# A change to a kernel

A Trainium2 kernel in Tile. Each change is traced through the code before it is run; then its result is given, and at the end why.

## The inputs

From the reference program:

~~~python
kernel_name = 'mk_conv_attn_hybrid_d2_conv_nchw128_a59702'
def setup_inputs(seed: int = 0):
    np.random.seed(seed)
    _w = jnp.asarray
    def _rec_inputs():
        import jax
        import jax.numpy as jnp
        _gk = jax.random.key(seed)
        x = -0.0006537 + 1.001 * jax.random.normal(jax.random.fold_in(_gk, 1), (8, 128, 48, 48), jnp.float32)
        return x
    x = _rec_inputs()
    def _L0_conv_setup():
        import jax, jax.numpy as jnp
        import numpy as np
        EMB = 16
        def _pos_table(side_len, d=EMB):
            pe = np.array([[p / np.power(10000.0, 2 * (j // 2) / d) for j in range(d)] if p != 0 else np.zeros(d) for p in range(side_len)])
            pe[1:, 0::2] = np.sin(pe[1:, 0::2])
            pe[1:, 1::2] = np.cos(pe[1:, 1::2])
            return jnp.asarray(pe, dtype=jnp.float32)
        def _pos_embeddings(side_len, d=EMB):
            t = _pos_table(side_len, d).reshape(d, side_len)
            px = jnp.broadcast_to(t[:, :, None], (d, side_len, side_len))
            py = jnp.broadcast_to(t[:, None, :], (d, side_len, side_len))
            return jnp.concatenate([px, py], axis=0)
        key = jax.random.key(seed)
        ks = jax.random.split(key, 7)
        B, C, S = (8, 128, 48)
        K = V = 128
        Cin = C + 2 * EMB
        sc = 0.02
        return {'x': jax.random.normal(ks[0], (B, C, S, S), dtype=jnp.float32), 'Wq': jax.random.normal(ks[1], (K, Cin), dtype=jnp.float32) * sc, 'bq': jax.random.normal(ks[2], (K,), dtype=jnp.float32) * sc, 'Wk': jax.random.normal(ks[3], (K, Cin), dtype=jnp.float32) * sc, 'bk': jax.random.normal(ks[4], (K,), dtype=jnp.float32) * sc, 'Wv': jax.random.normal(ks[5], (V, Cin), dtype=jnp.float32) * sc, 'bv': jax.random.normal(ks[6], (V,), dtype=jnp.float32) * sc}
    _L0_conv_all = _L0_conv_setup()
    _L0_conv_in = {k: v for k, v in _L0_conv_all.items() if k in ('Wq', 'bq', 'Wk', 'bk', 'Wv', 'bv', )}
    del _L0_conv_all
    def _L1_attn_setup():
        import jax, jax.numpy as jnp
        import numpy as np
        TEMPERATURE = 1.0
        key = jax.random.key(seed)
        x = jax.random.normal(key, (4, 4096, 128), dtype=jnp.float32)
        return {'x': x}
    _L1_attn_all = _L1_attn_setup()
    _L1_attn_in = {k: v for k, v in _L1_attn_all.items() if k in ()}
    del _L1_attn_all
    def _L1_ffn_setup():
        import jax, jax.numpy as jnp
        import numpy as np
        BN_EPS = 1e-05
        key = jax.random.key(seed)
        k1, k2, k3 = jax.random.split(key, 3)
        B, T, I, H = (64, 2048, 128, 128)
        x = jax.random.normal(k1, (B, T, I), dtype=jnp.float32)
        W = jax.random.normal(k2, (H, I), dtype=jnp.float32) * (1.0 / np.sqrt(I))
        V = jnp.linalg.qr(jax.random.normal(k3, (H, H), dtype=jnp.float32))[0]
        gamma = jnp.ones((H,), dtype=jnp.float32)
        beta = jnp.zeros((H,), dtype=jnp.float32)
        return {'x': x, 'W': W, 'V': V, 'gamma': gamma, 'beta': beta}
    _L1_ffn_all = _L1_ffn_setup()
    _L1_ffn_in = {k: v for k, v in _L1_ffn_all.items() if k in ('W', 'V', 'gamma', 'beta', )}
    del _L1_ffn_all
    return {
        "x": x,
        "L0_conv_Wq": _L0_conv_in["Wq"],
        "L0_conv_bq": _L0_conv_in["bq"],
        "L0_conv_Wk": _L0_conv_in["Wk"],
        "L0_conv_bk": _L0_conv_in["bk"],
        "L0_conv_Wv": _L0_conv_in["Wv"],
        "L0_conv_bv": _L0_conv_in["bv"],
        "L1_ffn_W": _L1_ffn_in["W"],
        "L1_ffn_V": _L1_ffn_in["V"],
        "L1_ffn_gamma": _L1_ffn_in["gamma"],
        "L1_ffn_beta": _L1_ffn_in["beta"],
    }
~~~

## The kernel

This version passes the check below. Parts that the changes do not touch are left out, as marked.

~~~python
import math
from collections import deque
from contextlib import ExitStack
from functools import partial
import numpy as np
import concourse.bass as bass
import concourse.tile as tile
from concourse import mybir
from concourse.bass import ds, ts
from concourse.masks import make_identity
from concourse._compat import with_exitstack
F32 = mybir.dt.float32
# ... lines 13 to 16 left out
DRAM = bass.MemoryType.DRAM
EMB = 16
NPE = 2 * EMB
GROUPS = 32
MASKED = -10000.0
SEGS = 96
SEG_GROUPS = 3
# ... lines 24 to 37 left out
    py = np.broadcast_to(t[:, None, :], (EMB, side, side))
    ones = np.ones((1, side, side), np.float32)
    return np.ascontiguousarray(np.concatenate([px, py, ones], axis=0).reshape(NPE + 1, side * side))
def position_parts(side):
    rows = position_rows(side)
    parts = np.zeros((NPE + 1, 2, side), np.float32)
# ... lines 44 to 47 left out
def general_path(ctx: ExitStack, tc: tile.TileContext, x, wq, bq, wk, bk, wv, bv, w_ffn, v_ffn, gamma, beta, pe, out):
    nc = tc.nc
    B, C, H, W = x.shape
    N = H * W
    P = 128
    assert C == P and N % P == 0
    NB = N // P
    CH = 512
    QC = 384
    NQ = N // QC
# ... lines 58 to 61 left out
    dpool = ctx.enter_context(tc.tile_pool(name="dram", bufs=1, space=DRAM))
    xs = cpool.tile([P, N, B], F32, tag="xs", name="xs")
    t2_d = dpool.tile([P, B, N], F32, tag="t2_d", name="t2_d")
# ... lines 65 to 83 left out
    with ExitStack() as actx:
        apool = actx.enter_context(tc.tile_pool(name="aconst", bufs=1))
# ... lines 86 to 90 left out
        work = actx.enter_context(tc.tile_pool(name="work", bufs=2))
        small = actx.enter_context(tc.tile_pool(name="small", bufs=3))
# ... lines 93 to 95 left out
        def psum_s(name):
            return ps_s.tile([P, CH], F32, tag="s", name=name)
# ... lines 98 to 134 left out
        wpT = apool.tile([NPE + 1, 3, P], F32, tag="wpT", name="wpT")
# ... lines 136 to 152 left out
        def pop(n=1):
            for _ in range(n):
                if pend:
                    pend.popleft()()
# ... lines 157 to 211 left out
        def causal_attention(b, q, k, vT):
# ... lines 213 to 215 left out
            done = [0]
# ... lines 217 to 246 left out
            def attend(i, ps, cs):
# ... lines 248 to 262 left out
                before = None
                for j in range(len(ch)):
# ... lines 265 to 268 left out
                    before = (j, pT)
# ... lines 270 to 277 left out
                on = work.tile([P, P], F32, tag="on", name=f"on_{b}_{i}")
# ... lines 279 to 290 left out
                    st = small.tile([P, 6], F32, tag="st", name=f"st_{b}_{i}")
# ... lines 292 to 305 left out
            before = None
            for i in range(NB):
# ... lines 308 to 313 left out
                before = (i, *exponentials(i, ss, nm))
# ... lines 315 to 319 left out
        def full_attention(b, xhT, xh, done):
            xt = xbuf[b]
            LAG = 2
            def tail(j, o, acc):
                c = {}
                cols = ts(j, QC)
                def residual():
# ... lines 327 to 331 left out
                    t2 = work.tile([P, QC], F32, tag="t2", name=f"t2_{b}_{j}")
# ... lines 333 to 338 left out
                        nc.tensor.transpose(tp[:, ts(g, P)], c["t2"][:, ts(g, P)], ident)
# ... lines 340 to 396 left out
        pop(len(pend))
    LS = N // SEGS
    TS = 8 * LS
    TZ = CH // B
    with ExitStack() as rctx:
        rc = rctx.enter_context(tc.tile_pool(name="rconst", bufs=1))
# ... lines 403 to 406 left out
        def load_t2(j):
            t2buf[j] = rp.tile([P, B, TS], F32, tag="t2r", name=f"t2r_{j}")
            nc.sync.dma_start(t2buf[j], t2_d[:, :, ts(j, TS)])
        load_t2(0)
        load_t2(1)
        mv = rc.tile([P, 2], F32, tag="bn_mv", name="bn_mv")
        nc.vector.bn_aggr(mv, stats)
        a = rc.tile([P, 1], F32, tag="bn_a", name="bn_a")
        rsqrt(rc, a, mv[:, 1:2], 1e-5, "bn")
        nc.vector.tensor_mul(a, a, gb[:, 0:1])
        c = rc.tile([P, 1], F32, tag="bn_c", name="bn_c")
        nc.vector.tensor_mul(c, mv[:, 0:1], a)
        nc.vector.tensor_sub(c, gb[:, 1:2], c)
        wa = rc.tile([P, P], F32, tag="wa", name="wa")
# ... lines 421 to 424 left out
        waT = rc.tile([P, P], F32, tag="waT", name="waT")
        nc.vector.tensor_copy(waT, pw[:, 0:P])
        crow = rc.tile([1, P], F32, tag="crow", name="crow")
        nc.vector.tensor_copy(crow, pw[0:1, P : 2 * P])
        orow = rc.tile([1, CH], F32, tag="orow", name="orow")
        nc.vector.memset(orow, 1.0)
        def inputs(j):
            z = ps_z.tile([P, TZ, B], F32, tag="z", name=f"z_{j}")
            nc.tensor.matmul(z, waT, xs[:, ts(j, TZ), :], start=True, stop=False)
            nc.tensor.matmul(z, crow, orow, start=False, stop=True)
            return z
        y0 = rc.tile([P, B], F32, tag="y0", name="y0")
# ... lines 437 to 439 left out
        for t in range(N):
            j, s = divmod(t, TZ)
            if s == 0:
                z = z_next
            if s == TZ // 2 and (j + 1) * TZ < N:
                z_next = inputs(j + 1)
            jj, ss = divmod(t, TS)
            if ss == 0:
                y = rp.tile([P, TS, B], F32, tag="y", name=f"y_{jj}")
                if (jj + 2) * TS < N:
# ... lines 450 to 453 left out
            if ss == TS - 1:
                o = rp.tile([P, LS, B, TS // LS], F32, tag="res", name=f"res_{jj}")
                nc.vector.tensor_add(
                    o, y.rearrange("p (s l) b -> p l b s", l=LS), t2buf.pop(jj).rearrange("p b (s l) -> p l b s", l=LS)
                )
                g, s0 = divmod(jj * TS // LS, SEGS // SEG_GROUPS)
                for l in range(LS):
                    nc.sync.dma_start(out[g, :, l, :, s0 : s0 + TS // LS], o[:, l])
class Chain:
    def __init__(self, steps, at):
        self.steps, self.at, self.done = deque(steps), at, 0
class Stream:
    HOP = 0.15
    def __init__(self):
        self.now, self.chains = 0.0, []
        self.free = {"DVE": 0.0, "ACT": 0.0, "POOL": 0.0}
    def spend(self, cost, ready=0.0):
        self.now = max(self.now, ready) + cost
        return self.now
    def then(self, at, ops):
        for engine, us in ops:
            if engine:
                at = max(at + self.HOP, self.free[engine]) + us
                self.free[engine] = at
            else:
                at += us
        return at + self.HOP
    def add(self, steps, after=0.0):
        chain = Chain(steps, self.now + after)
        self.chains.append(chain)
        return chain
    def run(self, chain):
        work, cost, ops = chain.steps.popleft()
        chain.done += 1
        if not chain.steps:
            self.chains.remove(chain)
        end = self.spend(cost, chain.at) if cost else max(self.now, chain.at)
        chain.at = self.then(end, ops)
        work()
    def tick(self):
        for _ in range(2):
            ready = [c for c in self.chains if c.at <= self.now]
            if not ready:
                return
            self.run(ready[0])
# ... lines 499 to 508 stand in the diff
        self.now = max(self.now, chain.at)
@with_exitstack
def fast_path(ctx: ExitStack, tc: tile.TileContext, x, pe, w_ffn, out, x_tok, w_qkv, w_pos, pe_rc, v_t, gamma_beta, flag):
    nc = tc.nc
    B, C, H, W = x.shape
    N = H * W
    P = 128
    assert C == P and N % P == 0
    NB = N // P
    CH = 512
    QC = 384
    NQ = N // QC
    QB = QC // P
    SCALE = 1.0 / math.sqrt(P)
    US = 4 / 2400.0
    x_v = x.rearrange("b c h w -> b c (h w)")
    cpool = ctx.enter_context(tc.tile_pool(name="const", bufs=1))
    dpool = ctx.enter_context(tc.tile_pool(name="dram", bufs=1, space=DRAM))
    LS = N // SEGS
    SG = SEGS // SEG_GROUPS
    SJ = QC // LS
    wx = cpool.tile([P, LS, B, SEGS], F32, tag="wx", name="wx")
# ... lines 531 to 536 stand in the diff
    ident = cpool.tile([P, P], F32, tag="ident", name="ident")
    make_identity(nc, ident)
    ones = cpool.tile([P, 1], F32, tag="ones", name="ones")
    nc.gpsimd.memset(ones, 1.0)
    mhalf = cpool.tile([P, QB], F32, tag="mhalf", name="mhalf")
    nc.gpsimd.memset(mhalf, -0.5)
    stats = cpool.tile([P, B * NQ, 6], F32, tag="stats", name="stats")
# ... lines 544 to 553 left out
    with ExitStack() as actx:
        apool = actx.enter_context(tc.tile_pool(name="aconst", bufs=1))
        big = actx.enter_context(tc.tile_pool(name="big", bufs=1))
        t1p = actx.enter_context(tc.tile_pool(name="t1p", bufs=NQ))
        pp = actx.enter_context(tc.tile_pool(name="pp", bufs=6))
        pbp = actx.enter_context(tc.tile_pool(name="pbp", bufs=2))
        tpool = actx.enter_context(tc.tile_pool(name="tpool", bufs=2))
        gpool = actx.enter_context(tc.tile_pool(name="gpool", bufs=3))
        qp = actx.enter_context(tc.tile_pool(name="qp", bufs=4))
        work = actx.enter_context(tc.tile_pool(name="work", bufs=2))
        work1 = actx.enter_context(tc.tile_pool(name="work1", bufs=1))
        small = actx.enter_context(tc.tile_pool(name="small", bufs=3))
        small2 = actx.enter_context(tc.tile_pool(name="small2", bufs=2))
# ... lines 567 to 569 left out
        def psum_s(name):
            return ps_s.tile([P, CH], F32, tag="s", name=name)
# ... lines 572 to 574 left out
        def chunk_tile(tag, name, holder=None, steps=0, bufs=2):
            if holder is not None:
                before = holders.setdefault(tag, deque([({}, 0)] * bufs))
                old, n = before.popleft()
                before.append((holder, steps))
                if "chain" in old:
                    st.advance(old["chain"], n)
            return (work if bufs == 2 else work1).tile([P, QC], F32, tag=tag, name=name)
# ... lines 583 to 585 left out
        def load_x(b, pieces=2):
            xbuf[b] = big.tile([P, N], F32, tag="x", name=f"x_{b}")
            for h in range(pieces):
                nc.sync.dma_start(xbuf[b][:, ts(h, N // pieces)], x_v[b, :, ts(h, N // pieces)])
# ... lines 590 to 601 left out
        nc.gpsimd.memset(triu, 1.0)
        nc.gpsimd.affine_select(
            out=triu, in_=triu, compare_op=ALU.is_ge, fill=0.0, base=0, pattern=[[1, P]], channel_multiplier=-1
        )
        shift = apool.tile([P, 1], F32, tag="shift", name="shift")
        nc.gpsimd.memset(shift, LN_SHIFT)
        wT = apool.tile([P, 3, P], F32, tag="wT", name="wT")
        pe_sb = [gpool.tile([P, N // 2], F32, tag="g", name=f"pe_{h}") for h in range(2)]
        wpT = tpool.tile([P, N // 2], F32, tag="t", name="wpT")[:, : 3 * P].rearrange("p (j c) -> p j c", j=3)
        SIDE = pe_rc.shape[-1]
        rcs = gpool.tile([P, N // 2], F32, tag="g", name="rcs")
        rc_sb = rcs[:, : 2 * SIDE]
        nc.scalar.dma_start(wpT[: NPE + 1], w_pos)
        nc.scalar.dma_start(rc_sb[: NPE + 1, :], pe_rc.rearrange("k i s -> k (i s)"))
        nc.sync.dma_start(wT, w_qkv)
        for h in range(2):
            nc.sync.dma_start(pe_sb[h][: NPE + 1, :], pe[:, ts(h, N // 2)])
        nc.sync.dma_start(w1, w_ffn)
        nc.sync.dma_start(vT_f, v_t)
        nc.sync.dma_start(gb, gamma_beta)
        def ffn_centred():
            s = small.tile([P, 1], F32, tag="gn_d", name="w_sum")
            nc.vector.tensor_reduce(s, w1, AX.X, ALU.add)
            nc.vector.tensor_scalar_mul(s, s, 1.0 / P)
            nc.vector.tensor_scalar(w1, w1, s, None, ALU.subtract)
        def ffn_turned():
# ... lines 628 to 630 left out
        same = apool.tile([P, R, SQ], F32, tag="same", name="same")
# ... lines 632 to 636 left out
        mine = apool.tile([P, NQ - 1, R, QB], F32, tag="mine", name="mine")
        nc.gpsimd.memset(mine, 1.0)
        nc.gpsimd.affine_select(
            out=mine, in_=mine, compare_op=ALU.is_ge, fill=0.0, base=0, pattern=[[0, NQ - 1], [-SQ, R], [0, QB]], channel_multiplier=1
        )
        nc.gpsimd.affine_select(
            out=mine, in_=mine, compare_op=ALU.is_ge, fill=0.0, base=SQ - 1, pattern=[[0, NQ - 1], [SQ, R], [0, QB]], channel_multiplier=-1
# ... lines 644 to 649 left out
        st = Stream()
        order = ExitStack()
        order.enter_context(tc.manual_schedule())
        EARLY = 3
        norm_of = {}
        def group_norm(b):
            xt = xbuf[b]
            c = {}
            def part1():
                gs = small2.tile([P, NQ, 6], F32, tag="gn_st", name=f"gn_st_{b}")
                for j in range(NQ):
# ... lines 661 to 664 left out
            def part2():
# ... lines 666 to 673 left out
                nc.vector.scalar_tensor_tensor(e, d, d, mv[:, 1:2], ALU.mult, ALU.add)
                c["mg"], c["e"] = mg, e
            def part3():
                tp = psum_t(f"gn_v_{b}")
                nc.tensor.matmul(tp[:, 0:1], grp, c["e"], start=True, stop=True)
                rs = small2.tile([P, 1], F32, tag="gn_rs", name=f"gn_rs_{b}")
# ... lines 680 to 687 stand in the diff
            ps = psum_s("pb_rc")
            for j in range(2):
                nc.tensor.matmul(
                    ps[:, ts(j, 2 * SIDE)], wpT[: NPE + 1, j, :], rc_sb[: NPE + 1, :], start=True, stop=True
                )
            nc.scalar.copy(rcs[:, 2 * SIDE : 6 * SIDE], ps[:, : 4 * SIDE])
# ... lines 694 to 700 stand in the diff
                k = QC // SIDE
                nc.gpsimd.tensor_add(
                    made[n][:, j, :].rearrange("p (i s) -> p i s", s=SIDE),
                    rc[:, j, ts(n, k)].unsqueeze(2).to_broadcast([P, k, SIDE]),
                    rc[:, j, SIDE:].unsqueeze(1).to_broadcast([P, k, SIDE]),
                )
            else:
                pe_c = pe_sb[n // (NQ // 2)][: NPE + 1, ts(n % (NQ // 2), QC)]
                ps = psum_s(f"pb_{n}_{j}")
                for m in range(0, QC, P):
                    nc.tensor.matmul(ps[:, ds(m, P)], pe_c[:, ds(m, P)], wpT[: NPE + 1, j, :], start=True, stop=True)
                nc.scalar.copy(made[n][:, j, :], ps[:, :QC])
            parts[n] += 1
            if parts[n] == 3:
# ... lines 715 to 735 stand in the diff
                    largest[b] = small2.tile([P, 2, NQ], F32, tag="largest", name=f"largest_{b}")
                mg, rs = norm_of[b]
                c["xn"] = chunk_tile("xn", f"xn_{b}_{n}", c, 4)
                nc.vector.tensor_scalar(c["xn"], xbuf[b][:, cols], mg, rs, ALU.subtract, ALU.mult)
            def part(j):
                def f():
                    xn = c["xn"]
                    ps = psum_s(f"pj_{b}_{n}_{j}")
# ... lines 744 to 748 left out
                    z = chunk_tile("z", f"z_{b}_{n}_{j}")
                    nc.vector.tensor_add(z, ps[:, :QC], c["pb"][:, j, :])
                    if j == 0:
                        queries[b, n] = qp.tile([P, QC], F32, tag="q", name=f"q_{b}_{n}")
                    dst = (queries[b, n], keys[b][:, cols], vals[b][:, cols])[j]
# ... lines 754 to 759 stand in the diff
                        if n == NQ - 1 and b + 1 < B:
                            st.add([(partial(load_x, b + 1), 0.0, [])], 5.0)
                return f
            def extremes():
                for i in range(2):
# ... lines 765 to 771 stand in the diff
            nc.vector.tensor_reduce(qk, largest[b], AX.X, ALU.max)
            nc.vector.tensor_mul(bound[:, b : b + 1], qk[:, 0:1], qk[:, 1:2])
        def moments(y, name, tag):
            mv = small.tile([P, QB, 2], F32, tag=f"mv_{tag}", name=f"mv_{name}")
            for g in range(QB):
# ... lines 777 to 794 left out
        def turned_back(src, name):
            tp = psum_t(name)
            out_ap = tp[:, :QC].rearrange("p (a g r) -> p g a r", a=R, g=QB)
            for g in range(QB):
                nc.tensor.transpose(out_ap[:, g], src[:, ts(g, P)], ident)
            return tp
        def turn_result(o, name, holder, blocks_first):
            ot = chunk_tile("o", f"ot_{name}", holder, 1)
# ... lines 803 to 809 left out
        def token_major(holder, ot, name, tag, steps):
            d = dpool.tile([P, QC], F32, tag=f"o_{tag}", name=f"o_d_{name}")
            def store():
                nc.sync.dma_start(d, ot)
            def load():
                holder["o"] = to = chunk_tile(tag, f"to_{name}", holder, steps, bufs=1)
# ... lines 816 to 818 left out
            return [(store, 0.0, [("", 5.0)]), (load, 0.0, [("", 5.0)])]
# ... lines 820 to 826 left out
        class Causal:
# ... lines 828 to 830 left out
            def items():
                chunks = []
                for j in range(NQ):
                    others, own = list(range(QB * j)), list(range(QB * j, QB * (j + 1)))
                    chunks.append(others[:QB] + own + others[QB:])
                return listed(chunks)
            @staticmethod
            def offset(j, m):
                return max(0, m - QB * j) * P
# ... lines 840 to 852 stand in the diff
                nc.tensor.matmul(s[:, off:QC], keys[b][:, ts(m, P)], queries[b, j][:, off:], start=True, stop=True)
                p = pp.tile([P, QC], F32, tag="p", name=f"p_{b}_{j}_{m}")
                nc.scalar.activation(p[:, off:], s[:, off:QC], AF.Exp, scale=SCALE)
                ops = [("ACT", 0.16 + (QC - off) * 0.00085)]
                if m >= QB * j:
                    nc.gpsimd.tensor_mul(p[:, off : off + P], p[:, off : off + P], triu)
                    ops.append(("POOL", 0.5))
                return p, st.then(st.spend((QC - off) * US), ops)
            def product(self, j, m, o, p, ready, first, last):
                b, off = self.b, self.offset(j, m)
                nc.tensor.matmul(o[:, off:QC], vals[b][:, ts(m, P)], p[:, off:], start=first, stop=last)
                st.spend((QC - off) * US, ready)
# ... lines 865 to 867 left out
                if self.sums[j][1] is None:
                    self.whose[j] = {}
                    a = chunk_tile("acc", f"acc_{b}_{j}", self.whose[j], 2 if CAUSAL_FAR and j < NQ - 1 else 1)
# ... lines 871 to 877 left out
                st.then(ready, [("DVE", 0.15 + (QC - off) * 0.00105)])
            def after(self, j, o):
                b = self.b
                cols = ts(j, QC)
                acc = self.sums.pop(j)[1]
                c = self.whose.pop(j)
                far = CAUSAL_FAR and j < NQ - 1
                if far:
                    ot = turn_result(o, f"c_{b}_{j}", c, False)
                    at = st.then(st.now, [("DVE", 0.57)])
                    through = token_major(c, ot, f"c_{b}_{j}", "toc", 5)
                else:
                    o_sb = chunk_tile("o", f"oc_{b}_{j}", c, 3)
                    nc.scalar.copy(by_block(o_sb), o[:, :QC].rearrange("p (a g r) -> p a g r", a=R, g=QB))
                    at = st.then(st.now, [("ACT", 0.5)])
# ... lines 893 to 895 left out
                def turn():
                    ta = chunk_tile("ta", f"ta_{b}_{j}", bufs=1)
                    nc.vector.transpose(ta, acc)
                    c["parts"] = small.tile([P, R * QB], F32, tag="parts", name=f"parts_{b}_{j}")
                    nc.vector.tensor_reduce(c["parts"], ta.rearrange("p (k c) -> p k c", c=SQ), AX.X, ALU.add)
                def sums():
                    tp = psum_t(f"dn_{b}_{j}")
                    k = R * QB
                    nc.tensor.matmul(tp[:, :k], same.rearrange("p a c -> p (a c)"), c["parts"], start=True, stop=True)
# ... lines 905 to 907 left out
                    nc.vector.tensor_reduce(ri, own.rearrange("p a g -> p g a"), AX.X, ALU.add)
                    nc.vector.reciprocal(ri, ri)
                    c["ri"] = ri
                def residual():
                    to = None if far else transposed(o_sb, f"oc_t_{b}_{j}")
                    for g in range(QB):
# ... lines 914 to 916 left out
                        nc.vector.scalar_tensor_tensor(
                            yg, block_of(c["o"], g) if far else to[:, ts(g, P)], c["ri"][:, g : g + 1], yg, ALU.mult, ALU.add
# ... lines 919 to 923 left out
                def normed():
                    if j == 0:
                        x_hat[b] = (
                            big.tile([P, NB, P], F32, tag="xhT", name=f"xhT_{b}"), big.tile([P, N], F32, tag="xh", name=f"xh_{b}")
# ... lines 928 to 930 left out
                def back():
                    tp = transposed(c["y"], f"tb_{b}_{j}")
                    nc.scalar.copy(x_hat[b][1][:, cols], tp[:, :QC])
                c["chain"] = normed_chunks[b, j] = st.add([
                    *through[:1],
                    (turn, 0.0, [("DVE", 1.05)]),
                    *through[1:],
                    (sums, 0.15, [("DVE", 0.55)]),
                    (residual, 0.0 if far else 0.35, [("DVE", 2.6)]),
                    (rooted, 0.0, [("POOL", 0.9)]),
                    (normed, 0.0, [("DVE", 1.1)]),
                    (back, 0.35, [("ACT", 0.5)]),
                ], max(at, st.free["DVE"]) + 0.2 - st.now)
        class Full:
            before = {}
            def __init__(self, b):
                self.b = b
                self.tsum, self.tiles, self.stored, self.loaded = {}, {}, {}, {}
                self.pairs = [(i, j) for j in range(NQ) for i in range(j)]
                self.used, self.to_store = 0, deque()
            @staticmethod
            def items():
                chunks = []
                for j in range(NQ):
                    behind = list(range(j + 1, NQ))
                    ahead = [("direct", QB * n + g) for n in ([0] + behind if j == 0 else behind + [j]) for g in range(QB)]
                    turn = [("turned", i, g) for i in range(j) for g in range(QB)]
# ... lines 958 to 971 left out
            def store(self):
                j, n, t, at = self.to_store.popleft()
                d = dpool.tile([P, R, QB * QB * SQ], F32, tag=f"e_{j}_{n}", name=f"e_{self.b}_{j}_{n}")
                nc.sync.dma_start(d, t.rearrange("p b j m r -> p b (j m r)"))
                self.stored[j, n] = d, max(at, st.now)
# ... lines 977 to 983 left out
            def turned(self, j, m, p, ready):
# ... lines 985 to 994 left out
                at = st.then(ready, [("DVE", 0.57)])
# ... lines 996 to 1004 left out
            def begin(self, j, what, first):
# ... lines 1006 to 1010 left out
                if first and b + 1 < B:
                    if j == 1:
                        norm_chain[b + 1] = st.add(group_norm(b + 1))
                    if j == NQ - 2:
                        st.finish(norm_chain[b + 1])
                        project(b + 1, 0)
                self.prefetch()
                if what[0] == "turned":
                    i, g = what[1:]
                    while (i, j) not in self.loaded:
                        while self.pairs[len(self.loaded)] not in self.stored:
                            self.store()
# ... lines 1023 to 1026 left out
                s = psum_s(f"s1_{b}_{j}_{m}")
# ... lines 1028 to 1030 left out
                return p, st.then(st.spend(QC * US), [("ACT", 0.58)])
            def product(self, j, what, o, p, ready, first, last):
# ... lines 1033 to 1039 left out
                else:
                    nc.tensor.matmul(o[:, :QC], xhT[:, what[1], :], p, start=first, stop=last)
                    st.then(ready, [("ACT", 0.2)])
                    if what[1] // QB > j:
                        self.turned(j, what[1], p, ready)
                st.spend(QC * US, ready)
            def after(self, j, o):
                b, rows, tsum = self.b, self.rows, self.tsum
                cols = ts(j, QC)
                c = {}
                last = b == B - 1 and j >= NQ - 2
                far = FULL_FAR and not (b == B - 1 and j >= NQ - 3)
                if far:
                    ot = turn_result(o, f"f_{b}_{j}", c, True)
                    at = st.then(st.now, [("DVE", 0.57)])
                    through = token_major(c, ot, f"f_{b}_{j}", "tof", 4)
                else:
                    o_sb = chunk_tile("o", f"of_{b}_{j}", c, 2)
                    nc.scalar.copy(o_sb, o[:, :QC])
                    at = st.then(st.now, [("ACT", 0.5)])
                    through = []
                F = len(through)
                def sums():
                    dn = small2.tile([P, QB], F32, tag="dn", name=f"dn_{b}_{j}")
                    nc.vector.tensor_reduce(dn, rows[:, QB * j : QB * (j + 1), : j + 1], AX.X, ALU.add)
                    n = NQ - 1 - j
                    if n:
# ... lines 1067 to 1072 left out
                        own = small2.tile([P, NQ - 1, R, QB], F32, tag="own", name=f"own_{b}_{j}")
# ... lines 1074 to 1077 left out
                        nc.vector.tensor_reduce(more, own[:, :n].rearrange("p n a g -> p g (n a)"), AX.X, ALU.add)
# ... lines 1079 to 1082 left out
                def residual():
                    tp = None if far else transposed(o_sb, f"of_t_{b}_{j}")
                    t2 = chunk_tile("t2", f"t2_{b}_{j}", c, 5 if last else 2 + F, bufs=1)
                    for g in range(QB):
                        aps = t2[:, ts(g, P)], t1_tok[b, j][:, ts(g, P)]
                        if far:
                            aps = [i.rearrange("p (k c) -> p k c", k=R) for i in aps]
                        nc.vector.scalar_tensor_tensor(
                            aps[0], block_of(c["o"], g) if far else tp[:, ts(g, P)], c["ri"][:, g : g + 1], aps[1], ALU.mult, ALU.add
                        )
                    c["t2"] = t2
                    c["mv"], c["ve"] = moments(t2, f"f{b}_{j}", "l2")
                    if not last:
                        c["tt"] = chunk_tile("turn", f"tt_{b}_{j}", c, 5 + F, bufs=1)
                        nc.vector.transpose(
                            c["tt"].rearrange("p (k g r) -> p g k r", k=R, g=QB), t2.rearrange("p (g k c) -> p g k c", g=QB, k=R)
                        )
                def rooted():
                    c["rs"] = roots[j % 2]
                    nc.gpsimd.tensor_tensor(c["rs"][:, :QB], c["ve"], mhalf, ALU.pow)
                    if b == B - 1 and j == NQ - 1:
                        idle(psum_s("idle_last"), 14)
                def turn_root():
                    nc.vector.transpose(roots_t[j % 2], c["rs"])
                def spread():
                    c["rs_d"] = dpool.tile([1, QC], F32, tag=f"rs_{j % 2}", name=f"rs_{b}_{j}")
# ... lines 1109 to 1111 left out
                    d = t2_d[:, b, cols].rearrange("(k c) (a f) -> a c k f", c=SQ, a=R)
                    for r in range(R):
                        nc.sync.dma_start(d[r], c["tt"][ts(r, SQ)].rearrange("c (k f) -> c k f", k=R))
                def fetch():
                    c["t2x"] = chunk_tile("t2x", f"t2x_{b}_{j}", c, 7 + F, bufs=1)
                    nc.sync.dma_start(c["t2x"], t2_d[:, b, cols])
# ... lines 1118 to 1126 stand in the diff
                    nc.vector.bn_stats(stats[:, b * NQ + j, :], c["scale"])
                def stored():
                    store()
                    nc.scalar.copy(wx[:, :, b, ts(j, SJ)], c["scale"].rearrange("p (s l) -> p l s", l=LS))
                def normed():
                    c["x2"] = chunk_tile("t2x", f"x2_{b}_{j}", c, 6, bufs=1)
# ... lines 1133 to 1145 stand in the diff
                    tp = turned_back(c["x2"], f"tx_{b}_{j}")
                    c["xc"] = chunk_tile("scale", f"xc_{b}_{j}", c, 7, bufs=1)
                    nc.scalar.copy(c["xc"], tp[:, :QC])
                def statistics():
                    tp = psum_t(f"wx_{b}_{j}")
                    nc.tensor.matmul(tp[:, :QC], w1T, c["xc"], start=True, stop=True)
                    if b == B - 1 and j == NQ - 1:
                        idle(psum_s("idle_last2"), 8)
# ... lines 1154 to 1165 stand in the diff
                    ]
                else:
                    steps = [
                        (turn_root, 0.0, [("DVE", 0.15)]),
                        (spread, 0.0, [("", 10.0)]),
                        (fetch, 0.0, [("", 9.0)]),
                        (product, QC * US, [("DVE", 1.0)]),
                        (stored, 0.0, [("ACT", 0.85)]),
                    ]
                c["chain"] = self.before["chain"] = st.add([
                    *through,
                    (sums, 0.15, [("DVE", 0.8)]),
                    (residual, 0.0 if far else 0.35, [("DVE", 3.2)]),
                    (rooted, 0.0, [("POOL", 0.9)]),
# ... lines 1180 to 1194 stand in the diff
        idle(psum_s("idle_m"), 4)
# ... lines 1196 to 1208 stand in the diff
            part, items = Causal(b), Causal.items()
            if b:
                for k in range(QB):
                    stream.insert(len(stream) - 2 * QB + k + 1, (part, *items[k]))
                items = items[QB:]
# ... lines 1214 to 1217 left out
        for n in range(len(stream) + LAG):
# ... lines 1219 to 1221 left out
            if n >= LAG:
# ... lines 1223 to 1225 left out
                part.product(j, what, o[part, j], *ready.pop(n - LAG), first, last)
                if last:
                    part.after(j, o.pop((part, j)))
# ... lines 1229 to 1233 left out
    G = SEG_GROUPS
    TZ = 2
    TO = [4] + [2] * (G - 1)
    assert LS * SEGS == N and WARM % TZ == 0 and LS % TO[0] == 0 and SG * B * TZ == CH
    with ExitStack() as rctx:
        rc = rctx.enter_context(tc.tile_pool(name="rconst", bufs=1))
        rst = [rctx.enter_context(tc.tile_pool(name=f"rst{g}", bufs=4 if g == 0 else 6)) for g in range(G)]
        rres = rctx.enter_context(tc.tile_pool(name="rres", bufs=6))
        rlast = rctx.enter_context(tc.tile_pool(name="rlast", bufs=4))
# ... lines 1243 to 1252 stand in the diff
        nc.gpsimd.memset(zero, 0.0)
        pw = ps_w.tile([P, CH], F32, tag="w", name="pw")
        zs = [deque() for _ in range(G)]
        banks = [deque() for _ in range(G)]
        for t in range(-WARM, -WARM + 2 * TZ, TZ):
            for g in range(G):
                z = ps_z[g].tile([P, TZ, B, SG], F32, tag="z", name=f"z_{g}_{t}")
                nc.tensor.matmul(z.rearrange("p t b s -> p (t b s)"), zero[:, :P], zero, start=True, stop=True)
                banks[g].append(z)
        idle(pw[:, 2 * P :], 8)
        mv = rc.tile([P, 2], F32, tag="bn_mv", name="bn_mv")
        nc.vector.bn_aggr(mv, stats)
        a = rc.tile([P, 1], F32, tag="bn_a", name="bn_a")
        rsqrt(rc, a, mv[:, 1:2], 1e-5, "bn")
        nc.vector.tensor_mul(a, a, gb[:, 0:1])
        c = rc.tile([P, 1], F32, tag="bn_c", name="bn_c")
        nc.vector.tensor_mul(c, mv[:, 0:1], a)
        nc.vector.tensor_sub(c, gb[:, 1:2], c)
        def inputs(g, t):
            z = banks[g].popleft() if banks[g] else ps_z[g].tile([P, TZ, B, SG], F32, tag="z", name=f"z_{g}_{t}")
            s0 = g * SG
            if t >= 0:
                nc.vector.tensor_scalar(z, wx[:, t : t + TZ, :, s0 : s0 + SG], a, c, ALU.mult, ALU.add)
            else:
                before = wx[:, LS + t : LS + t + TZ]
                if g:
                    nc.vector.tensor_scalar(z, before[:, :, :, s0 - 1 : s0 + SG - 1], a, c, ALU.mult, ALU.add)
                else:
                    nc.vector.tensor_scalar(z[:, :, :, 1:], before[:, :, :, : SG - 1], a, c, ALU.mult, ALU.add)
                    nc.vector.tensor_scalar(z[:, :, :, 0:1], before[:, :, :, 0:1], a, c, ALU.mult, ALU.add)
            return z
        prev, warm, y = [], [], [None] * G
        for g in range(G):
            y0 = rc.tile([P, B, SG], F32, tag=f"y0_{g}", name=f"y0_{g}")
            nc.gpsimd.memset(y0, 0.5)
            prev.append(y0)
            warm.append(rc.tile([P, B, SG], F32, tag=f"warm_{g}", name=f"warm_{g}"))
            zs[g].append(inputs(g, -WARM))
        d = rc.tile([P, G, B, SG], F32, tag="d", name="d")
        dm = rc.tile([P, G], F32, tag="dm", name="dm")
        def seams(g):
            n = SG if g < G - 1 else SG - 1
            nc.vector.tensor_sub(d[:, g, :, : SG - 1], prev[g][:, :, : SG - 1], warm[g][:, :, 1:])
            if n == SG:
                nc.vector.tensor_sub(d[:, g, :, SG - 1 :], prev[g][:, :, SG - 1 :], warm[g + 1][:, :, 0:1])
# ... lines 1298 to 1306 stand in the diff
        fl = rc.tile([1, 4], F32, tag="fl", name="fl")
        nc.vector.reduce_max(fl[:, 0:1], pw[0:1, :B], AX.X)
        nc.vector.tensor_scalar(fl[:, 1:2], fl[:, 0:1], LOGIT_BOUND / SCALE, None, ALU.is_gt)
        for t in range(-WARM, LS):
            s = t % TZ
            for g in range(G):
                if s == 0 and t + TZ < LS:
                    zs[g].append(inputs(g, t + TZ))
                so = t % TO[g]
                if so == 0:
                    y[g] = rst[g].tile([P, TO[g], B, SG], F32, tag="y", name=f"y_{g}_{t}")
# ... lines 1318 to 1321 left out
                prev[g] = to
                if t == -1 and g == 0:
                    nc.vector.memset(warm[0][:, :, 0:1], 0.0)
                if s == TZ - 1:
                    zs[g].popleft()
# ... lines 1327 to 1338 stand in the diff
        for k, (l0, g) in enumerate((l, g) for l in range(LM, LS, TZ) for g in range(G)):
            add_residual(g, l0, ys[g, l0])
            if k:
                continue
            nc.tensor.matmul(pw[0:1, P : P + 1], off, ones[:, 0:1], start=True, stop=True)
            nc.vector.tensor_scalar(flag, pw[0:1, P : P + 1], fl[:, 1:2], 0.5, ALU.add, ALU.is_gt)
# ... lines 1345 to 1358 left out
def kernel(**inputs):
# ... lines 1360 to 1363 left out
    for name in _INS:
        a = np.ascontiguousarray(inputs[name])
        arrays[f"in_{name}_dram"] = a
        args.append(nc.dram_tensor(f"in_{name}_dram", a.shape, mybir.dt.from_np(a.dtype), kind="ExternalInput").ap())
    shape = arrays["in_x_dram"].shape
    args.append(nc.inline_tensor(position_rows(shape[2]), name="position_rows").ap())
    B, C, H, W = shape
# ... lines 1371 to 1380 left out
    for name, a in more.items():
        arrays[f"in_{name}_dram"] = a = np.ascontiguousarray(a)
        laid.append(nc.dram_tensor(f"in_{name}_dram", a.shape, mybir.dt.from_np(a.dtype), kind="ExternalInput").ap())
    G, L = SEG_GROUPS, H * W // SEGS
    args.append(nc.dram_tensor("out_0_dram", (G, C, L, B, SEGS // G), F32, kind="ExternalOutput").ap())
# ... lines 1386 to 1389 left out
~~~

## The check

Each version is built for the chip and then run in the instruction-level simulator with its race detector on. The run must end, and the outputs must be finite and agree with the reference within bounds. A version can fail by a data race, a semaphore race, a deadlock, NaN or inf, wrong values, a read of memory that it has not written, or a refusal by the build. The simulator fills memory that was never written with NaN and refuses most reads of bytes that still belong to an earlier tile. Tile gives a tile its slot at its first write; tiles of one tag take their slots in the order in which the code first writes them, while other ready work may be reordered; a deadlock over slots is found when the kernel is built. The race detector takes semaphore waits and drains, with what follows from them, as order. Queue order serves between TensorE's matmuls and transposes, except in the row-tile case below; on another engine it does not order a compute instruction's write after an earlier compute instruction's read, whatever the distance. It also counts as data races, when nothing orders them, two engines on one PSUM bank and 32-partition quadrant, reads included; two matmuls from different row tiles of one tiling mode into one bank and quadrant; and two Pool instructions in which different Q7 cores both read or both write the same 16 partitions, the cores being counted from each operand's start partition. A wait on an engine's compute instruction covers its earlier compute instructions. Most reads of SBUF or PSUM bytes last written under another tensor's name are refused, padding included.

## Change 1, to the kernel above

~~~diff
--- before.py
+++ after.py
@@ -499,10 +499,6 @@
     def advance(self, chain, done):
         while chain.done < done:
             self.run(chain)
-    def reach(self, chain, done):
-        self.advance(chain, done)
-        if chain.done == done:
-            self.now = max(self.now, chain.at)
     def finish(self, chain):
         while chain.steps:
             self.run(chain)
@@ -531,6 +527,7 @@
     t2_d = dpool.tile([P, B, N], F32, tag="t2_d", name="t2_d")
     LM = LS - 4
     t2l_d = dpool.tile([P, LS - LM, B, SG], F32, tag="t2l_d", name="t2l_d")
+    t2s_d = dpool.tile([P, SEG_GROUPS - 1, B, LS, SG], F32, tag="t2s_d", name="t2s_d")
     posb_d = dpool.tile([P, NQ, 3, QC], F32, tag="posb_d", name="posb_d")
     SQ = 32
     R = P // SQ
@@ -680,8 +677,8 @@
                 rsqrt(small2, rs, tp[:, 0:1], 1e-5, "gn")
                 norm_of[b] = c["mg"], rs
             return [(part1, 0.0, [("DVE", 3.6)]), (part2, 0.15, [("DVE", 0.6)]), (part3, 0.15, [("DVE", 0.15), ("POOL", 0.9)])]
-        keys, vals, queries, largest, projected = {}, {}, {}, {}, {}
-        pos, pos_loads, made, parts = {}, {}, {}, [0] * NQ
+        keys, vals, queries, largest, projected, ends = {}, {}, {}, {}, {}, {}
+        pos, pos_loads, made, making, parts = {}, {}, {}, {}, [0] * NQ
         rc = rcs[:, 2 * SIDE : 6 * SIDE].rearrange("p (j s) -> p j s", j=2)
         assert QC % SIDE == 0
         def position_sums():
@@ -694,7 +691,7 @@
         def positions(n, j):
             if n not in made:
                 if n < 2:
-                    pos[0, n] = made[n] = pbp.tile([P, 3, QC], F32, tag="pb", name=f"pb_0_{n}")
+                    made[n] = pbp.tile([P, 3, QC], F32, tag="pb", name=f"pb_0_{n}")
                 else:
                     made[n] = tpool.tile([P, 3 * QC], F32, tag="t", name=f"pb_0_{n}").rearrange("p (j c) -> p j c", j=3)
             if j < 2:
@@ -715,21 +712,22 @@
                 nc.sync.dma_start(posb_d[:, n], made[n])
         def load_positions(b, n):
             def f():
-                if b == 0:
-                    st.advance(making, 3 * (n - 1))
                 pos[b, n] = pbp.tile([P, 3, QC], F32, tag="pb", name=f"pb_{b}_{n}")
                 nc.sync.dma_start(pos[b, n], posb_d[:, n])
-            if b < B:
+            if 0 < b < B:
                 pos_loads[b, n] = st.add([(f, 0.0, [])], st.free["DVE"] - st.now)
         def project(b, n):
             cols = ts(n, QC)
             c = {}
             def normed():
                 if n > 1:
-                    st.finish(projected[b, n - 2])
+                    st.advance(projected[b, n - 2], 4)
+                    st.advance(ends[b, n - 2], 1)
                 if (b, n) in pos_loads:
                     st.finish(pos_loads[b, n])
-                c["pb"] = pos.pop((b, n))
+                if b == 0 and n:
+                    st.advance(making[n], 1 if n < 4 else 3)
+                c["pb"] = pos.pop((b, n)) if b else made[n]
                 if n == 0:
                     keys[b] = big.tile([P, N], F32, tag="k", name=f"k_{b}")
                     vals[b] = big.tile([P, N], F32, tag="vT", name=f"vT_{b}")
@@ -754,6 +752,12 @@
                     nc.vector.scalar_tensor_tensor(dst, z, 0.01, z, ALU.mult, ALU.max)
                     c[j] = dst
                     if j == 2:
+                        ends[b, n] = st.add([(extremes, 0.0, [("DVE", 1.1)])], 6.0)
+                        if b == 0 and 4 <= n + 2 < NQ:
+                            making[n + 2] = st.add([
+                                (partial(positions, n + 2, i), 0.0 if i < 2 else QC * US, [("POOL", 1.0) if i < 2 else ("ACT", 0.5)])
+                                for i in (2, 0, 1)
+                            ], 3.0)
                         load_positions(*divmod(b * NQ + n + 2, NQ))
                         if n + 1 < EARLY:
                             project(b, n + 1)
@@ -765,7 +769,6 @@
                     nc.vector.tensor_reduce(largest[b][:, i, n : n + 1], c[i], AX.X, ALU.max, apply_absolute_value=True)
             steps = [(normed, 0.0, [("DVE", 0.75)])]
             steps += [(part(j), QC * US, [("DVE", 0.0 if j < 2 else 3.4)]) for j in range(3)]
-            steps.append((extremes, 0.0, [("DVE", 1.1)]))
             c["chain"] = projected[b, n] = st.add(steps)
         def bounds(b):
             qk = small2.tile([P, 2], F32, tag="qk", name=f"qk_{b}")
@@ -840,13 +843,12 @@
             def begin(self, j, m, first):
                 b = self.b
                 if first:
-                    st.reach(projected[b, j], 4)
-                    if b == 0 and 0 < j < EARLY:
-                        idle(psum_s(f"idle_{j}"), 8)
+                    st.finish(projected[b, j])
                     if j + EARLY < NQ:
                         project(b, j + EARLY)
                     if j == NQ - 1:
-                        st.finish(projected[b, j])
+                        for n in range(NQ):
+                            st.advance(ends[b, n], 1)
                         bounds(b)
                 off = self.offset(j, m)
                 s = psum_s(f"s_{b}_{j}_{m}")
@@ -1118,9 +1120,8 @@
                     c["scale"] = chunk_tile("scale", f"scale_{b}_{j}", c, 8 + F, bufs=1)
                     nc.sync.dma_start(c["scale"], c["rs_d"][0].partition_broadcast(P))
                 def product():
-                    if j < SG // SJ:
-                        keep(c["t2x"])
-                        st.then(st.now, [("ACT", 0.85)])
+                    keep(c["t2x"])
+                    st.then(st.now, [("ACT", 0.85)])
                     tp = psum_t(f"wx_{b}_{j}")
                     nc.tensor.matmul(tp[:, :QC], w1T, c["t2x"], start=True, stop=True)
                     nc.vector.tensor_mul(c["scale"], tp[:, :QC], c["scale"])
@@ -1133,13 +1134,19 @@
                     normalize(c["x2"], c["t2"], c["mv"], c["rs"])
                 before = self.before.get("chain")
                 def keep(t2x):
+                    k = j % (SG // SJ)
                     if before is not None:
-                        st.finish(before)
-                    if j == 0:
-                        self.t2c = work1.tile([P, LS, SG], F32, tag="t2c", name=f"t2c_{b}")
-                    nc.scalar.copy(self.t2c[:, :, ts(j, SJ)], t2x.rearrange("p (s l) -> p l s", l=LS))
+                        st.advance(before, 7 if k else len(before.steps) + before.done)
+                    if k == 0:
+                        self.t2c = work1.tile([P, LS, SG], F32, tag="t2c", name=f"t2c_{b}_{j}")
+                    nc.scalar.copy(self.t2c[:, :, ts(k, SJ)], t2x.rearrange("p (s l) -> p l s", l=LS))
                 def store():
-                    if j == SG // SJ - 1:
+                    g, k = divmod(j, SG // SJ)
+                    if k < SG // SJ - 1:
+                        return
+                    if g:
+                        nc.sync.dma_start(t2s_d[:, g - 1, b], self.t2c)
+                    else:
                         nc.sync.dma_start(out[0, :, :LM, b, :], self.t2c[:, :LM])
                         nc.sync.dma_start(t2l_d[:, :, b, :], self.t2c[:, LM:])
                 def back():
@@ -1154,12 +1161,11 @@
                     nc.vector.bn_stats(stats[:, b * NQ + j, :], tp[:, :QC])
                     nc.scalar.copy(wx[:, :, b, ts(j, SJ)], tp[:, :QC].rearrange("p (s l) -> p l s", l=LS))
                 def keep_last():
-                    tt = chunk_tile("turn", f"tt_{b}_{j}", c, 4, bufs=1)
-                    nc.scalar.copy(tt, turned_back(c["t2"], f"tk_{b}_{j}")[:, :QC])
-                    nc.sync.dma_start(t2_d[:, b, cols], tt)
+                    keep(turned_back(c["t2"], f"tk_{b}_{j}")[:, :QC])
+                    store()
                 if last:
                     steps = [
-                        (keep_last, 0.35, [("ACT", 0.5)]),
+                        (keep_last, 0.35, [("ACT", 0.85)]),
                         (normed, 0.0, [("DVE", 1.1)]),
                         (back, 0.35, [("ACT", 0.5)]),
                         (statistics, QC * US, [("DVE", 0.55), ("ACT", 0.85)]),
@@ -1180,15 +1186,14 @@
                     *steps,
                 ], max(at, st.free["DVE"]) + 0.2 - st.now)
         norm_chain = {}
-        st.add([(ffn_centred, 0.0, [("DVE", 0.5)]), (ffn_turned, 0.12, [("DVE", 0.2)])], 40.0)
+        st.add([(ffn_centred, 0.0, [("DVE", 1.4)]), (ffn_turned, 0.12, [("DVE", 0.2)])], 60.0)
         def idle(tp, n):
             for _ in range(n):
                 nc.tensor.matmul(tp[:, :P], ident, ident, start=True, stop=True)
         idle(psum_s("idle"), 12)
         position_sums()
-        for n in range(2):
-            for j in range(2):
-                positions(n, j)
+        for j in range(2):
+            positions(0, j)
         idle(psum_s("idle_x"), 9)
         gn = st.add(group_norm(0))
         st.advance(gn, 2)
@@ -1196,13 +1201,13 @@
         st.finish(gn)
         idle(psum_s("idle_v"), 5)
         project(0, 0)
+        st.advance(projected[0, 0], 1)
+        for n in range(1, 4):
+            for j in range(2):
+                positions(n, j)
         st.advance(projected[0, 0], 3)
-        for n in range(2):
-            positions(n, 2)
-        making = st.add([
-            (partial(positions, n, j), 0.0 if j < 2 else QC * US, [("POOL", 1.0) if j < 2 else ("ACT", 0.5)])
-            for n in range(2, NQ) for j in (2, 0, 1)
-        ], 6.0)
+        positions(0, 2)
+        making.update({n: st.add([(partial(positions, n, 2), QC * US, [("ACT", 0.5)])], 1.0) for n in range(1, 4)})
         LAG = 3
         stream = []
         for b in range(B):
@@ -1243,10 +1248,10 @@
         ps_z = [rctx.enter_context(tc.tile_pool(name=f"ps_z{g}", bufs=2, space=PSUM)) for g in range(G)]
         ps_w = rctx.enter_context(tc.tile_pool(name="ps_w", bufs=1, space=PSUM))
         rctx.enter_context(tc.manual_schedule())
-        t2s = [None] + [rc.tile([P, B, SG * LS], F32, tag=f"t2s_{g}", name=f"t2s_{g}") for g in range(1, G)]
+        t2s = [None] + [rc.tile([P, B, LS, SG], F32, tag=f"t2s_{g}", name=f"t2s_{g}") for g in range(1, G)]
         for g in range(1, G):
             for b in range(0, B, 4):
-                nc.sync.dma_start(t2s[g][:, b : b + 4], t2_d[:, b : b + 4, ts(g, SG * LS)])
+                nc.sync.dma_start(t2s[g][:, b : b + 4], t2s_d[:, g - 1, b : b + 4])
         t2l = rc.tile([P, LS - LM, B, SG], F32, tag="t2l", name="t2l")
         nc.sync.dma_start(t2l, t2l_d)
         zero = rc.tile([P, CH], mybir.dt.bfloat16, tag="zero", name="zero")
@@ -1298,9 +1303,9 @@
             nc.vector.tensor_reduce(dm[:, g : g + 1], d[:, g, :, :n], AX.XY, ALU.max, apply_absolute_value=True)
         ys = {}
         def add_residual(g, l0, yt):
-            engine, pool = (nc.gpsimd, rres) if l0 < LM else (nc.vector, rlast)
+            engine, pool = (nc.gpsimd, rres) if l0 < LM - TZ else (nc.vector, rlast)
             r = pool.tile([P, TZ, B, SG], F32, tag="r", name=f"r_{g}_{l0}")
-            t2 = t2s[g].rearrange("p b (s l) -> p l b s", l=LS)[:, l0 : l0 + TZ] if g else t2l[:, l0 - LM : l0 - LM + TZ]
+            t2 = t2s[g].rearrange("p b l s -> p l b s")[:, l0 : l0 + TZ] if g else t2l[:, l0 - LM : l0 - LM + TZ]
             engine.tensor_add(r, yt, t2)
             nc.sync.dma_start(out[g, :, l0 : l0 + TZ], r)
         nc.tensor.matmul(pw[0:1, :B], ones[:, 0:1], bound, start=True, stop=True)
@@ -1327,12 +1332,14 @@
                     l0 = t + 1 - TZ
                     ys[g, l0] = y[g][:, so + 1 - TZ : so + 1]
                     if 0 <= l0 and (g or l0 >= LM):
-                        if l0 < LM:
+                        if l0 < LM - TZ:
                             add_residual(g, l0, ys[g, l0])
                     elif l0 >= 0 and so == TO[0] - 1:
                         nc.gpsimd.dma_start(out[0, :, t + 1 - TO[0] : t + 1], y[0], accum_op=ALU.add)
                 if t == LS - 1:
                     seams(g)
+                elif t == LM + 1 and g:
+                    add_residual(g, LM - TZ, ys[g, LM - TZ])
         off = rc.tile([P, 1], F32, tag="off", name="off")
         nc.vector.tensor_reduce(off, dm, AX.X, ALU.max)
         nc.vector.tensor_scalar(off, off, STATE_TOL, None, ALU.is_gt)
~~~

### Trace

1. Hunks in diff order.
 - `reach` removed; `begin` used it.
 - New DRAM `t2s_d` [128, 2, 8, 24, 32].
 - Dicts `ends` and `making` added; `pos[0, n]` no longer set.
 - `load_positions` skips b = 0.
 - `normed` in `project`: waits on `projected[b, n-2]` step 4, `ends[b, n-2]` and `making[n]`; reads `made[n]` directly for b = 0.
 - `part(2)` starts `ends[b, n]` and, for n = 2, 3, `making[n + 2]`.
 - `extremes` leaves the projection chain (5 steps to 4).
 - `begin`: `finish` instead of `reach`, idle matmuls dropped, all `ends` run at j = 5.
 - `product`, `keep`, `store`, `keep_last`: tag "t2c" holds two chunks at a time, stored to `t2s_d`.
 - Setup: `positions(n, 0..1)` for n = 1..3 emitted early, `positions(n, 2)` for 1..3 as chains.
 - Recurrence: `t2s` reshaped and loaded from `t2s_d`; group residual at LM-2 moved to t = LM+1 on Vector.

2. Numbers: N = 2304, QC = 384, NQ = 6, LS = 24, SG = 32, SJ = 16, SG // SJ = 2, LM = 20, B = 8.

3. `ends`: does the entry exist when read? `normed` for n calls `st.advance(projected[b, n - 2], 4)`; the fourth step is `part(2)`, which sets `ends[b, n]`. Then `st.advance(ends[..], 1)` runs its single step. For `begin` at j = 5, `st.finish(projected[b, j])` creates `ends[b, 5]` before the loop over n. Query tiles have 4 slots; `extremes` of n is emitted by `normed` of n+2, ahead of the query of n+4. That closes it.

4. `keep` with k = 1: `st.advance(before, 7)`. With F = 0 the steps are sums, residual, rooted, turn_root, spread, fetch, product, so seven steps run through `product`, which is step 7. Could chunk j be copied before chunk j-1 has made `t2c`? `fetch` of j takes `chunk_tile("t2x", ..., c, 7 + F, bufs=1)`, which advances the previous holder to 7. The line in `chunk_tile`, `st.advance(old["chain"], n)`, orders it. For b = 7, j = 5, `before` is chain j = 4 with 3 + 4 = 7 steps, so 7 is exactly its end and no empty `popleft` follows.

5. `t2c` replacement: at k = 0 the argument `len(before.steps) + before.done` is the whole chain, so `store` of the odd chunk is emitted before the new tile's first write. One slot suffices.

6. `t2s_d[:, g-1, b]` is [128, 24, 32] and `t2c` is [P, 24, 32]. `divmod(j, 2)` gives g = 1 for j = 2, 3 and g = 2 for j = 4, 5; stores occur at j = 3 and j = 5, `keep_last` covering j = 4, 5 of b = 7. All 8 batches and both groups are written before the load. The read view `p b l s -> p l b s` matches `yt` [P, 2, 8, 32].

7. Recurrence: l0 = 18 is skipped by `l0 < LM - TZ` and done at t = 21 for g = 1, 2 with `ys[g, 18]`. `rst` for those groups has 6 slots and TO = 2, so the y of t = 18, 20 are both live; no shortage. In `rlast` (4 slots), the r tiles are released by their output DMAs.

8. Positions now. Who owns tag "t" of `tpool` (`bufs=2`)? First `wpT = tpool.tile([P, N // 2], F32, tag="t", name="wpT")`, written by `nc.scalar.dma_start(wpT[: NPE + 1], w_pos)`. Then, for n >= 2, `made[n] = tpool.tile([P, 3 * QC], F32, tag="t", ...)`. 1152 floats either way, two slots.

9. Life of `wpT`: every `positions(n, 2)` has `nc.tensor.matmul(ps[:, ds(m, P)], pe_c[...], wpT[: NPE + 1, j, :], ...)`, up to n = 5. It therefore holds one slot until `making[5]`, which is only created in `part(2)` of (0, 3).

10. Before the change: `pb_0_2` took the second slot, its three parts were made in sequence, and the DMA to `posb_d` was its last reader; then `pb_0_3` took the slot. Batch 0 reread the values through `pbp`. The removed `st.advance(making, 3 * (n - 1))` and reload were that path.

11. After the change, by hand. `st.advance(projected[0, 0], 1)`, then n = 1: `pb_0_1` in `pbp` (slots: `pb_0_0`, `pb_0_1`). n = 2, j = 0: `nc.gpsimd.tensor_add` first-writes `pb_0_2`, taking the second "t" slot. n = 3, j = 0: `nc.gpsimd.tensor_add` first-writes `pb_0_3`. Slots: `wpT` live, `pb_0_2` live. None is free.

12. Can `wpT` be released first? Its readers for n = 0..3 follow in the code and those for n = 4, 5 copy into `pb_0_4` and `pb_0_5`, also tag "t" and first written after `pb_0_3`. The PSUM bank of `pb_4_2` empties only through that copy, and `making[5]` follows chunk 3, whose adds read `pb_0_3` itself. So `wpT` cannot free the slot.

13. Can `pb_0_2` be released first? Its readers are the posb DMA and the Vector adds `nc.vector.tensor_add(z, ps[:, :QC], c["pb"][:, j, :])` of project (0, 2). Do those depend on Pool work behind the blocked write? Code order is held by `tc.manual_schedule()`. `project(0, 2)` is added only in `part(2)` of (0, 1). Stream items 0..2 are chunk j = 0; item 3 begins j = 1 and does `st.finish(projected[0, 1])`. With LAG = 3 the product of item 0 belongs to that same trip. Timed steps of (0, 2) wait for their `at`, since (0, 1)'s last part books 3.4 us of DVE, so its remaining parts fall behind that product on PE.

14. The product of item 0 reads `p` after `nc.gpsimd.tensor_mul(p[:, off : off + P], ..., triu)`, since m = 0 >= 0. That multiply stands on Pool after the `pb_0_3` write, and the Trainium skill, in "PSUM — Partial Sum Buffer", has the GpSimd queue as strict FIFO. Loop: `pb_0_3` write waits for `pb_0_2` release; release waits for (0, 2) matmuls and adds; these sit behind the product on PE; the product waits for the Pool multiply; the multiply waits behind the `pb_0_3` write.

15. Exact tick placement in the main loop is left out, but even with (0, 2) pulled early, the release is emitted after the first write that needs it, and the write is on an in-order queue under manual order. The `wpT` branch is closed independently. Nothing printed gives tag "t" a third slot.

16. Weighing: accumulation, store and recurrence edits hold on the printed lines. The slot shortage in tag "t" is met in setup, on every schedule, with three live tiles over two slots. The expected first failure is a slot deadlock found at build time.

Verdict before the run: it deadlocks (chance of passing: 8 in 100).

### Result

The version deadlocked.

~~~text
DeadlockException: Deadlock detected!
Tile pb_0_3_265 (needed by I-266, InstTensorTensor from kernel.py::699) is waiting for a slot of tag 't' of pool 'tpool' (bufs=2); all of that tag's slots are held by pb_0_2_262, wpT_145.
If the tiles on a line above must be live at the same time, raise bufs= for their tag or give some of them another tag.
  line 1393, in kernel: with tile.TileContext(nc) as tc:
~~~

## Trying a fix

Step 11 found it: `pb_0_3` (I-266, `InstTensorTensor`) finds both slots of tag 't' of `tpool` (bufs=2) held by `pb_0_2` and `wpT`. `wpT` needs other storage; `work1`'s "t2x" has its exact 384 floats, printed uses come later, and no space is added.

~~~diff
--- before.py
+++ after.py
@@ -605,5 +605,5 @@
         wT = apool.tile([P, 3, P], F32, tag="wT", name="wT")
         pe_sb = [gpool.tile([P, N // 2], F32, tag="g", name=f"pe_{h}") for h in range(2)]
-        wpT = tpool.tile([P, N // 2], F32, tag="t", name="wpT")[:, : 3 * P].rearrange("p (j c) -> p j c", j=3)
+        wpT = work1.tile([P, QC], F32, tag="t2x", name="wpT").rearrange("p (j c) -> p j c", j=3)
         SIDE = pe_rc.shape[-1]
         rcs = gpool.tile([P, N // 2], F32, tag="g", name="rcs")
~~~

`pb_0_2` and `pb_0_3` then fill tag "t"; `pb_0_4` and `pb_0_5` follow after the emitted last readers of those two. The last `wpT` matmul precedes the first `fetch`, so "t2x" frees in order, and the space total is unchanged. Left-out users of "t2x" and the PSUM slots behind `turned_back` in `keep_last`, taken before `keep` advances the earlier chain, remain risks. A pass is likelier than not. Chance of passing: 77 in 100.

The patched version passed the check.

The run confirms the cure for the check: with `wpT` under "t2x", the build finds no slot deadlock and the outputs agree; the patched version was not run on a chip. The risks named in the forecast, left-out users of "t2x" and the PSUM slots in `keep_last`, did not show. The change stays whole; only the first write of the next "t2x" tile now also waits for the last use of `wpT`. Tag "scale" of `work1`, of the same size and with its printed uses as late, is another candidate, not tested.

## Why change 1 failed

The rule is the check's: a tile gets its slot at its first write, and tiles of one tag are first written in code order, so a first write waits until a slot of its tag is free, and the build reports a deadlock where no tile that holds one can be released without that write. Before the change, the last reader of `pb_0_2` was its store to `posb_d`, and batch 0 reloaded the values through `pbp`; one slot beside `wpT` was therefore enough. After it, `pb_0_2` is also read by the adds of project (0, 2), which stand in the code after the first write of `pb_0_3`, and `wpT` is still needed up to n = 5.

On a chip. The build stops while the instructions are being ordered, so no program exists and nothing reaches a chip.

The trace in hindsight. Steps 8, 9, 11 and 12 decided it, and they hold: two slots, `wpT` live to n = 5, then two more tiles. Steps 13 and 14 place the product of item 0 against project (0, 2) by inference about a loop whose lines are partly left out; the message does not confirm that particular loop. Step 15's remark that the release is emitted after the write does not by itself make a cycle; the message settles the shortage, not its route. The `ends`, `t2c`, `t2s_d` and recurrence edits of steps 3 to 7 are also in the patched version, so its pass bears them out for the check, though no run tested them one by one.

To carry over. When a change writes tiles of a tag earlier or reads them directly in place of a reloaded copy, list every tile of that tag live at each first write, long-lived setup tiles under the same tag included, and compare the count, the new tile included, with `bufs`. Where it is greater, ask whether one of the earlier tiles can be released without that write; if none can, the build deadlocks.
